# Gated recurrent mixer followed by two-expert mixture-of-experts feed-forward layer

A Trainium2 kernel in raw Bass for eight cores, and a series of changes to it. Each change is traced through the code, then its result is given.

Phase A normalises the input into `xnT`. The tensor engine then runs 128 projection units whose PSUM banks ACT reads with sigmoids and DVE reads in `scan`. The last group of units is interleaved with the first 27 of 32 output tiles, where DVE adds the projection to `xr` and computes router scores, ACT produces `hi`, and `positions` counts the rows per expert. Phase B reuses the phase-A memory: the sync queue streams expert weights through 13 `ring` slots, the gpsimd queue gathers token rows, and the tensor engine runs 512-row expert blocks. Counting semaphores order the queues against each other: `p_a`, `p_o` and `p_1` for tensor work, `a_g`, `v_u`, `v_add` and `v_tab` for reads of PSUM, and one semaphore per DMA buffer slot or group of slots.

## The inputs

The reference program's inputs, by name, type and shape, before any split over the cores:

~~~text
L0_attn_x: float32 [8, 4096, 1024]
L0_attn_ls_scale: float32 [512]
L0_attn_rs_scale: float32 [512]
L0_attn_split_scale: float32 [1024]
L0_attn_Wk: float32 [1024, 2048]
L0_attn_Wugg: float32 [1024, 6144]
L0_attn_Wout: float32 [2048, 1024]
L0_ffn_Wr: float32 [1024, 4]
L0_ffn_br: float32 [4]
L0_ffn_W1: float32 [4, 1024, 4096]
L0_ffn_b1: float32 [4, 4096]
L0_ffn_W2: float32 [4, 4096, 1024]
L0_ffn_b2: float32 [4, 1024]
~~~

## The kernel

This version passes the check below. Parts that the changes do not touch are left out, as marked.

~~~python
import contextlib
import numpy as np
import concourse.bass as bass
import concourse.mybir as mybir
from concourse.bass_utils import run_bass_kernel_spmd
F32 = mybir.dt.float32
BF16 = mybir.dt.bfloat16
I32 = mybir.dt.int32
AF = mybir.ActivationFunctionType
ALU = mybir.AluOpType
AX = mybir.AxisListType
D = 1024
S = 4096
STN = 2048
DFF = 4096
NE = 4
T = 512
MT = 4
KC = 8
NG = 4
NCH = S // T
NT = S // 128
JF = 32
NFULL = 2 * S // T - NE + 1
NMORE = NE - 1
NB = NFULL + NE + NMORE
CAP = S + T
NSLOT = NE * CAP
PAD = S
R = 13
LN_EPS = 1e-5
RMS_EPS = 1e-8
SEMS = ("l_c l_b1v l_x0 l_x1 l_x2 l_x3 l_x4 l_x5 l_x6 l_x7 l_wa0 l_wa1 l_wa2 l_wa3 l_wx l_wo l_wrb l_tini st_o0 st_o1 st_o2 st_o3 l_om0 l_om1 "
# ... lines 34 to 39 left out
LAG = 5
LATE = 16
FIRST = 3
JPOS = 12
JEXP = 8
def block_order():
    order = [("full", q) for q in range(NFULL - NE)]
    for e in range(NE):
        order += [("end", e), ("full", NFULL - NE + e)]
    return order + [("full", NFULL + q) for q in range(NMORE)]
ORDER = block_order()
NQ = NFULL + NMORE
def entry(b):
    kind, k = ORDER[b]
    return k if kind == "full" else NQ + k
def unit_order():
    units = []
    for g in range(NG):
        if g in (0, NG - 1):
            units += [(g, c, jj) for c in range(NCH) for jj in range(4)]
        else:
            units += [(g, c, jj) for h in range(2) for jj in range(4) for c in range(4 * h, 4 * h + 4)]
    return units
UNITS = unit_order()
NU = len(UNITS)
LAST = {(g, jj): i for i, (g, c, jj) in enumerate(UNITS)}
def tensor_order():
    seq = []
    for i, (g, c, jj) in enumerate(UNITS):
        seq.append(("P", i))
        if g == 0 and c + 1 < NCH:
            seq += [("T", c + 1, f) for f in ((0,), (1,), (2, 3), ())[jj]]
        if i == 30:
            seq.append(("B", 0))
        if g == NG - 1:
            seq += out_order(i - (NU - 32) - LAG)
    for t in range(32 - LAG, NT):
        seq += out_order(t)
    return seq + [("R", NCH - 1)]
def out_order(t):
    if t < 0:
        return []
    return [("O", t)] + ([("R", t // 4 - 1)] if t % 4 == 2 and t >= 4 else [])
def bank_order(seq):
    bank, before, last, n = {}, {}, {}, 0
    for what in seq:
        for w in {"P": range(4), "R": range(1)}.get(what[0], ()):
            key = what + (w,)
            if what[0] == "R":
                b = 5
            else:
                n = (n + 1) % (6 if what[1] < NU - 32 else 5)
                b = n
            bank[key] = b
            before[key] = last.get(b)
            last[b] = key
    return bank, before
SEQ = tensor_order()
BANK, BEFORE = bank_order(SEQ)
class Own:
    def __init__(self, eng, sem):
        self.eng, self.sem, self.n, self.at = eng, sem, {}, None
    def wait(self):
        if self.at is not None:
            self.eng.wait_ge(self.sem[self.at], self.n[self.at])
    def inc(self, instr, name, by=1):
        instr.then_inc(self.sem[name], by)
        self.n[name] = self.n.get(name, 0) + by
        self.at = name
def gate_value(i, w):
    return 3 * i + {0: 1, 2: 2, 3: 3}[w]
def build_program():
    nc = bass.Bass("TRN2", target_bir_lowering=False)
    x_in = nc.dram_tensor("x_in", [S, D], F32, kind="ExternalInput").ap()
    ls_in = nc.dram_tensor("ls_scale", [512], F32, kind="ExternalInput").ap()
    rs_in = nc.dram_tensor("rs_scale", [512], F32, kind="ExternalInput").ap()
    sp_in = nc.dram_tensor("split_scale", [D], F32, kind="ExternalInput").ap()
    wk_in = nc.dram_tensor("Wk", [D, STN], F32, kind="ExternalInput").ap()
    wugg_in = nc.dram_tensor("Wugg", [D, 3 * STN], F32, kind="ExternalInput").ap()
    wout_in = nc.dram_tensor("Wout", [STN, D], F32, kind="ExternalInput").ap()
    wr_in = nc.dram_tensor("Wr", [D, NE], F32, kind="ExternalInput").ap()
    br_in = nc.dram_tensor("br", [NE], F32, kind="ExternalInput").ap()
    w1_in = nc.dram_tensor("W1", [NE, D, DFF], F32, kind="ExternalInput").ap()
    b1_in = nc.dram_tensor("b1", [NE, DFF], F32, kind="ExternalInput").ap()
    w2_in = nc.dram_tensor("W2", [NE, DFF, D], F32, kind="ExternalInput").ap()
    b2_in = nc.dram_tensor("b2", [NE, D], F32, kind="ExternalInput").ap()
    y_out = nc.dram_tensor("y_out", [S, D], F32, kind="ExternalOutput").ap()
    sW1 = nc.dram_tensor("sW1", [NE, 8, 128, KC, 512], BF16, kind="Internal").ap()
    sW2 = nc.dram_tensor("sW2", [NE, 8, 128, 8, 512], BF16, kind="Internal").ap()
    souts = nc.dram_tensor("souts", [NCH, 128, 12, T], BF16, kind="Internal").ap()
    sxn2 = nc.dram_tensor("sxn2", [S, D], BF16, kind="Internal").ap()
    stab = nc.dram_tensor("stab", [NSLOT, 2], I32, kind="Internal").ap()
# ... lines 132 to 139 left out
    with contextlib.ExitStack() as stack:
        E = stack.enter_context
        idb = E(nc.sbuf_tensor("idb", [128, 128], BF16))
        tri = E(nc.sbuf_tensor("tri", [128, 128], BF16))
        ones = E(nc.sbuf_tensor("ones", [128, 128], BF16))
        sc_sb = E(nc.sbuf_tensor("sc_sb", [128, KC], F32))
        cst = E(nc.sbuf_tensor("cst", [128, 2], F32))
        brb = E(nc.sbuf_tensor("brb", [128, NE], F32))
        iuv = E(nc.sbuf_tensor("iuv", [128, NE, NE], I32))
        eoff = E(nc.sbuf_tensor("eoff", [128, 16], F32))
        ids = E(nc.sbuf_tensor("ids", [128, NT], I32))
        hcar = E(nc.sbuf_tensor("hcar", [128, 16], F32))
        bnb = E(nc.sbuf_tensor("bnb", [128, MT, 2, 6], F32))
        mv = E(nc.sbuf_tensor("mv", [128, MT, 2, 2], F32))
        st4 = E(nc.sbuf_tensor("st4", [128, 2, MT], F32))
        tt = E(nc.sbuf_tensor("tt", [128, 12], F32))
        ln = E(nc.sbuf_tensor("ln", [128, 12], F32))
        sq = E(nc.sbuf_tensor("sq", [128, 12], F32))
        g8 = E(nc.sbuf_tensor("g8", [128, MT, 2], F32))
        m1 = E(nc.sbuf_tensor("m1", [128, NT], F32))
        aa = E(nc.sbuf_tensor("aa", [128, NT], F32))
        bb = E(nc.sbuf_tensor("bb", [128, NT], F32))
        nm8 = E(nc.sbuf_tensor("nm8", [128, MT, 2], F32))
        sm = E(nc.sbuf_tensor("sm", [128, NT, 2], F32))
        m2n = E(nc.sbuf_tensor("m2n", [128, NT], F32))
        ssq = E(nc.sbuf_tensor("ssq", [128, NT], F32))
        brd = E(nc.sbuf_tensor("brd", [128, NE], F32))
        lnv2 = E(nc.sbuf_tensor("lnv2", [128, NT], F32))
        r2 = E(nc.sbuf_tensor("r2", [128, NT], F32))
        nb2 = E(nc.sbuf_tensor("nb2", [128, NT], F32))
        lraw = E(nc.sbuf_tensor("lraw", [128, NT, NE], F32))
        lg = E(nc.sbuf_tensor("lg", [128, MT, NE], F32))
        mx = E(nc.sbuf_tensor("mx", [128, MT], F32))
        ex = E(nc.sbuf_tensor("ex", [128, MT, NE], F32))
        gt = E(nc.sbuf_tensor("gt", [128, 2, MT, NE, NE], F32))
        lu = E(nc.sbuf_tensor("lu", [128, 2, NE, NE], F32))
        win = E(nc.sbuf_tensor("win", [128, MT, NE], F32))
        fs = E(nc.sbuf_tensor("fs", [128, 2, MT, NE], F32))
        mkb = E(nc.sbuf_tensor("mkb", [128, MT, NE], BF16))
        cm = E(nc.sbuf_tensor("cm", [128, NE], F32))
        cms = E(nc.sbuf_tensor("cms", [128, NE], F32))
        cmf = E(nc.sbuf_tensor("cmf", [128, NE], BF16))
        wn = E(nc.sbuf_tensor("wn", [128, MT, NE], F32))
        s2 = E(nc.sbuf_tensor("s2", [128, MT], F32))
        slot = E(nc.sbuf_tensor("slot", [128, MT, NE], F32))
        sel = E(nc.sbuf_tensor("sel", [128, 2, MT, NE], F32))
        tabr = E(nc.sbuf_tensor("tabr", [128, 2, 2, MT, 2], I32))
        sidx = E(nc.sbuf_tensor("sidx", [128, 2, 2, MT], I32))
        cmb = E(nc.sbuf_tensor("cmb", [128, NE], BF16))
        cnt = E(nc.sbuf_tensor("cnt", [128, NE], F32))
        p4 = E(nc.sbuf_tensor("p4", [128, MT], F32))
        few = E(nc.sbuf_tensor("few", [128, NE], F32))
        fe = E(nc.sbuf_tensor("fe", [128, 2], F32))
        oh = E(nc.sbuf_tensor("oh", [128, NE], F32))
        kt = E(nc.sbuf_tensor("kt", [128, NE, 8], F32))
        ktg = E(nc.sbuf_tensor("ktg", [128, NE, 8], F32))
        kb = E(nc.sbuf_tensor("kb", [128, NE], F32))
        cb = E(nc.sbuf_tensor("cb", [128, NE], F32))
        bio = E(nc.sbuf_tensor("bio", [128, NQ], F32))
        sch = E(nc.sbuf_tensor("sch", [128, 4, NB], F32))
        pcol = E(nc.sbuf_tensor("pcol", [128, 1], F32))
        schi = E(nc.sbuf_tensor("schi", [128, NQ], I32))
        rem = E(nc.sbuf_tensor("rem", [128, MT, NE], F32))
        dcnt = E(nc.sbuf_tensor("dcnt", [128, NE], F32))
        rti = E(nc.sbuf_tensor("rti", [128, NE + NMORE], I32))
        tix = E(nc.sbuf_tensor("tix", [128, NB, MT], I32))
        b1s = E(nc.sbuf_tensor("b1s", [128, 128], F32))
        b1c = E(nc.sbuf_tensor("b1c", [128, 2, JF], F32))
        tabc = E(nc.sbuf_tensor("tabc", [128, NB, MT, 2], I32))
        phase_a = contextlib.ExitStack()
        A = phase_a.enter_context
        xnT = A(nc.sbuf_tensor("xnT", [128, NCH, KC, T], BF16))
        wa = A(nc.sbuf_tensor("wa", [128, 4, KC, 4, 128], BF16))
        ktile = A(nc.sbuf_tensor("ktile", [128, 2, T + 1], F32))
        ut = A(nc.sbuf_tensor("ut", [128, 2, T], F32))
        hneg = A(nc.sbuf_tensor("hneg", [128, 2, T], F32))
        gob = A(nc.sbuf_tensor("gob", [128, 2, T], BF16))
        ost = A(nc.sbuf_tensor("ost", [128, 4, T], BF16))
        early = contextlib.ExitStack()
        xl = early.enter_context(nc.sbuf_tensor("xl", [128, 8, D], F32))
        xn1 = early.enter_context(nc.sbuf_tensor("xn1", [128, 8, D], BF16))
        idf = early.enter_context(nc.sbuf_tensor("idf", [128, 128], F32))
        b1v = early.enter_context(nc.sbuf_tensor("b1v", [128, 128], F32))
        iii = early.enter_context(nc.sbuf_tensor("iii", [128, 128], I32))
        tini = early.enter_context(nc.sbuf_tensor("tini", [128, NSLOT // 128, 2], I32))
        lsrs = early.enter_context(nc.sbuf_tensor("lsrs", [128, 2, KC], F32))
        early.close()
        late = contextlib.ExitStack()
        wout = late.enter_context(nc.sbuf_tensor("wout", [128, 16, D], BF16))
        wrd = late.enter_context(nc.sbuf_tensor("wrd", [128, NE - 1, D], F32))
        xr = late.enter_context(nc.sbuf_tensor("xr", [128, MT, D], F32))
        om0 = late.enter_context(nc.sbuf_tensor("om0", [128, 16, T], BF16))
        hi = late.enter_context(nc.sbuf_tensor("hi", [128, 2, D], BF16))
        junk = late.enter_context(nc.sbuf_tensor("junk", [128, D], BF16))
        junk2 = late.enter_context(nc.sbuf_tensor("junk2", [128, D], BF16))
        late.close()
        phase_a.close()
        acc = E(nc.sbuf_tensor("acc", [128, MT, D], F32))
        xg = E(nc.sbuf_tensor("xg", [128, MT, D], BF16))
        xT = E(nc.sbuf_tensor("xT", [128, KC, T], BF16))
        ring_x = E(nc.sbuf_tensor("ring_x", [128, 4, 4096], BF16))
        ring_a = E(nc.sbuf_tensor("ring_a", [128, 4, 4096], BF16))
        b2b = E(nc.sbuf_tensor("b2b", [128, 2, D], F32))
        ring_s = E(nc.sbuf_tensor("ring_s", [128, 5136], BF16))
        h1 = E(nc.sbuf_tensor("h1", [128, JF, T], BF16))
        ring_w = E(nc.sbuf_tensor("ring_w", [128, 6144], BF16))
        yg = E(nc.sbuf_tensor("yg", [128, MT, D], F32))
        ring_o = E(nc.sbuf_tensor("ring_o", [128, 2, 4096], BF16))
        ring_j = E(nc.sbuf_tensor("ring_j", [128, 4096], BF16))
        ring = ([ring_x[:, i, :] for i in range(4)] + [ring_a[:, i, :] for i in range(4)]
                + [ring_s[:, 0:4096], ring_o[:, 0, :], ring_o[:, 1, :], ring_w[:, 0:4096], ring_j[:]])
        pb = [E(nc.psum_tensor(f"pb{i}", [128, 512], F32)) for i in range(8)]
        pbb = [pb[i][:].bitcast(BF16) for i in range(8)]
        sem = {n: E(nc.semaphore(n)) for n in SEMS}
        om1 = xnT[:, 0:2].rearrange("p c k t -> p (c k) t")
        wax = om0[:].rearrange("p k t -> p (k t)").rearrange("p (s k w c) -> p s k w c", s=2, w=4, c=128)
        def om(c, k):
            return om0[:, k, :] if c % 2 == 0 else om1[:, (k + 4) % 16, :]
        def weights(g, c, jj):
            if g == 1 and jj < 2:
                return wax[:, jj]
            if (g, c, jj) == (NG - 1, 0, 3):
                return wax[:, 0]
            return wa[:, jj]
        wrraw = xr[:].rearrange("p m d -> p (m d)").rearrange("p (d e) -> p d e", e=NE)
        def conv(gp, k):
            e, i = k // 16, k % 16
            if i < 8:
                gp.dma_start(out=sW1[e, i], in_=w1_p[e][:, :, i * 512:(i + 1) * 512]).then_inc(sem[f"cv{e}"], 16)
            else:
                h, g = (i - 8) // 4, (i - 8) % 4
                gp.dma_start(out=sW2[e, i - 8], in_=w2_p[e, h, g]).then_inc(sem[f"cv{e}"], 16)
        def sync_program(sp):
            def load_x(t):
                if t >= 8:
                    sp.wait_ge(sem["a_x1"], t - 7)
                    if t < 12:
                        sp.wait_ge(sem["v_x1"], t - 7)
                sp.dma_start(out=xl[:, t % 8, :], in_=x_t[t]).then_inc(sem[f"l_x{t % 8}"], 16)
# ... lines 279 to 295 left out
            def load_wr():
                sp.wait_ge(sem["a_x1"], NT)
                sp.wait_ge(sem["p_t1"], 4 * NCH)
                sp.wait_ge(sem["l_tini"], 16)
                sp.wait_ge(sem["p_b1"], 1)
                sp.dma_start(out=xr[:].rearrange("p m d -> p (m d)"),
                             in_=wr_in.rearrange("d e -> (d e)")[None, :].broadcast_to([128, D * NE])
                             ).then_inc(sem["l_wrb"], 16)
            def store_outs(i):
                g, c, jj = UNITS[i]
                sp.wait_ge(sem["v_o"], i + 1)
                sp.dma_start(out=souts[c][:, 4 * g + jj, :], in_=ost[:, i % 4, :]).then_inc(sem[f"st_o{i % 4}"], 16)
            def load_om(c):
                if c == 0:
                    sp.wait_ge(sem["p_a"], 4 * (NU - 28))
                elif c == 1:
                    sp.wait_ge(sem["p_a"], 4 * (NU - 24))
                else:
                    sp.wait_ge(sem["p_o"], 4 * (c - 1))
                for k in range(4):
                    sp.wait_ge(sem[f"st_o{k}"], 16 * (NU - 32) // 4)
                for k in (0, 4, 8):
                    sp.dma_start(out=om0[:, k:k + 4, :] if c % 2 == 0 else om1[:, k + 4:k + 8, :],
                                 in_=souts[c][:, k:k + 4, :]).then_inc(sem[f"l_om{c % 2}"], 16)
            for i, (g, c, jj) in enumerate(UNITS):
# ... lines 321 to 326 left out
                if g < NG - 1:
                    store_outs(i)
            for c in range(NCH):
                load_om(c)
            sp.wait_ge(sem["v_first"], 1)
            sp.wait_ge(sem["a_b1"], 1)
            sp.wait_ge(sem["v_o"], NU)
            def load_biases(b, e):
                sp.dma_start(out=b1c[:, b % 2, :], in_=b1s[:, e * JF:(e + 1) * JF]).then_inc(sem["l_b1"], 16)
                sp.dma_start(out=b2b[:, b % 2, :],
                             in_=b2_in[e][None, :].broadcast_to([128, D])).then_inc(sem["l_b2"], 16)
            def load_piece(b, i, e):
                n = 16 * b + i
                if n >= R:
                    wait_piece_used(sp, n - R)
                elif n < 8:
                    sp.wait_ge(sem["p_a"], 4 * NU)
                elif n == 9:
                    sp.wait_ge(sem["p_o"], 4 * (NCH - 1))
                elif n == 11:
                    sp.wait_ge(sem["v_dot"], NT)
                elif n == 12:
                    sp.wait_ge(sem["a_hi"], NT)
                    for k in range(2):
                        sp.wait_ge(sem[f"st_h{k}"], 16 * NT // 2)
                src = sW1[e, i] if i < 8 else sW2[e, i - 8]
                sp.dma_start(out=ring[n % R], in_=src.rearrange("p k c -> p (k c)")
                             ).then_inc(sem[f"l_r{n % R}"], 16)
            def block_weights(b):
# ... lines 356 to 359 left out
                if kind == "end":
                    expert_weights(b, k)
                    return
                with sp.register(f"e{b}") as r:
                    sp.reg_load(r, schi[0:1, k:k + 1])
# ... lines 365 to 367 left out
            def expert_weights(b, e):
                sp.wait_ge(sem[f"cv{e}"], 16 * 16)
                load_biases(b, e)
                for i in range(16):
                    load_piece(b, i, e)
            each_block(sp, block_weights)
        def each_block(eng, body):
            body(0)
            eng.wait_ge(sem["v_sched"], 1)
            used = [eng.alloc_register(f"{eng.engine.name}_used{k}") for k in range(NMORE)]
            for k in range(NMORE):
                eng.reg_load(used[k], rti[0:1, NE + k:NE + k + 1])
            for b in range(1, NB - NMORE):
                body(b)
            more_blocks(eng, body, used)
        def more_blocks(eng, body, used):
            b = NB - len(used)
            with eng.If_ne(used[0], 0):
                body(b)
                if len(used) > 1:
                    more_blocks(eng, body, used[1:])
        def wait_piece_used(eng, n):
            b, i = n // 16, n % 16
            if i < 8:
                eng.wait_ge(sem["p_1"], JF * b + 4 * i + 4)
            else:
                h, g = (i - 8) // 4, (i - 8) % 4
                if g < 3:
                    eng.wait_ge(sem["p_2p"], 6 * b + 3 * h + g + 1)
                else:
                    eng.wait_ge(sem["p_2"], 8 * b + 4 * h + 4)
        def gpsimd_program(gp):
# ... lines 400 to 415 left out
            def load_wa(g, jj, to, s):
                j = 4 * g + jj
                col = slice(j * 128, (j + 1) * 128)
                gp.dma_start(out=to[:, :, 0, :], in_=wugg_p[:, :, 1, col]).then_inc(s, 16)
                gp.dma_start(out=to[:, :, 1, :], in_=wugg_p[:, :, 0, col]).then_inc(s, 16)
                gp.dma_start(out=to[:, :, 2, :], in_=wk_p[:, :, col]).then_inc(s, 16)
                gp.dma_start(out=to[:, :, 3, :], in_=wugg_p[:, :, 2, col]).then_inc(s, 16)
            def load_group(g, jj):
                load_wa(g, jj, weights(g, 1, jj), sem[f"l_wa{jj}"])
            def scatter_table(c):
                gp.wait_ge(sem["v_tab"], c + 1)
                if c == 0:
                    gp.wait_ge(sem["l_tini"], 16)
                for k in range(2):
                    for m in range(MT):
                        gp.indirect_dma_start(
                            out=stab, out_offset=bass.IndirectOffsetOnAxis(ap=sidx[:, c % 2, k, m:m + 1], axis=0),
                            in_=tabr[:, c % 2, k, m, :], in_offset=None,
                            bounds_check=slot_end, oob_is_err=False).then_inc(sem[f"st_t{c % 2}"], 16)
            load_group(0, 0)
            gp.wait_ge(sem["l_x3"], 16)
            for jj in range(1, 4):
                load_group(0, jj)
            n_conv = 0
            for i, (g, c, jj) in enumerate(UNITS):
                if i in (12, 18):
                    gp.wait_ge(sem["p_a"], 4 * (i + 1))
                    load_group(1, (i - 12) // 6)
                if i in (44, 48):
                    gp.wait_ge(sem["p_a"], 4 * (i + 1))
                    load_group(2, (i - 44) // 4)
                if g + 1 < NG and i == LAST[g, jj] and not (g < 2 and jj < 2):
                    gp.wait_ge(sem["p_a"], 4 * (i + 1))
                    load_group(g + 1, jj)
# ... lines 450 to 455 left out
                    gp.wait_ge(sem["a_x1"], NT)
                    gp.dma_start(out=wout[:, 4 * k:4 * k + 4, :],
                                 in_=wout_p[:, 4 * k:4 * k + 4, :]).then_inc(sem["l_wo"], 16)
                if i >= 2 and i % 2 == 0 and n_conv < 64 - LATE:
                    gp.wait_ge(sem["p_a"], 4 * (i + 1))
                    conv(gp, n_conv)
                    n_conv += 1
            def load_xr(t):
                if t == 0:
                    gp.wait_ge(sem["v_wr"], 1)
                if t >= 4:
                    gp.wait_ge(sem[f"st_y{t % 4}"], 16 * (t // 4))
                    gp.wait_ge(sem["v_dot"], t - 3)
                    gp.wait_ge(sem["a_hi"], t - 3)
                gp.dma_start(out=xr[:, t % 4, :], in_=x_t[t]).then_inc(sem[f"l_xr{t % 4}"], 16)
            def store_y(t):
                gp.wait_ge(sem["v_add"], t + 1)
                gp.dma_start(out=y_t[t], in_=xr[:, t % 4, :]).then_inc(sem[f"st_y{t % 4}"], 16)
            def store_hi(t):
                gp.wait_ge(sem["a_hi"], t + 1)
                gp.dma_start(out=xn2_t[t], in_=hi[:, t % 2, :]).then_inc(sem[f"st_h{t % 2}"], 16)
            def gather_tab(b):
                if b == 0:
                    gp.wait_ge(sem["v_first"], 1)
                    for i in range(2):
                        gp.wait_ge(sem[f"st_t{i}"], 16 * 8 * (FIRST + 1) // 2)
                if b == 1:
                    gp.wait_ge(sem["v_sched"], 1)
                    for i in range(2):
                        gp.wait_ge(sem[f"st_t{i}"], 16 * 8 * NCH // 2)
                for m in range(MT):
                    gp.indirect_dma_start(
                        out=tabc[:, b, m, :], out_offset=None, in_=stab,
                        in_offset=bass.IndirectOffsetOnAxis(ap=tix[:, entry(b), m:m + 1], axis=0),
                        bounds_check=slot_end, oob_is_err=False).then_inc(sem[f"l_id{b % 2}"], 16)
            def gather_x(b):
                if b == 0:
                    gp.wait_ge(sem["p_a"], 4 * (NU - 32 + 4 * 3))
                    for i in range(2):
                        gp.wait_ge(sem[f"st_h{i}"], 16 * 2 * (FIRST + 1))
                else:
                    gp.wait_ge(sem["p_x"], 4 * b)
                if b == 1:
                    for i in range(2):
                        gp.wait_ge(sem[f"st_h{i}"], 16 * NT // 2)
                gp.wait_ge(sem[f"l_id{b % 2}"], 64 * (b // 2 + 1))
                rows, end = (sxn2, row_end) if b > 0 else (sxn2[0:T * (FIRST + 1)], first_end)
                for m in range(MT):
                    gp.indirect_dma_start(
                        out=xg[:, m, :], out_offset=None, in_=rows,
                        in_offset=bass.IndirectOffsetOnAxis(ap=tabc[:, b, m, 0:1], axis=0),
                        bounds_check=end, oob_is_err=False).then_inc(sem["l_xg"], 16)
            for t in range(3):
                load_xr(t)
            for t in range(NT):
                if t >= 1:
                    store_hi(t - 1)
                if t + 3 < NT:
                    load_xr(t + 3)
                store_y(t)
                if t % 4 == 3 and t >= 4:
                    scatter_table(t // 4 - 1)
                if t == 4 * (FIRST + 2) + 4:
                    gather_tab(0)
                if t == 4 * (FIRST + 2) + 5:
                    gather_x(0)
            store_hi(NT - 1)
            def gather_y(b):
                for m in range(MT):
                    gp.indirect_dma_start(
                        out=yg[:, m, :], out_offset=None, in_=y_out,
                        in_offset=bass.IndirectOffsetOnAxis(ap=tabc[:, b, m, 0:1], axis=0),
                        bounds_check=row_end, oob_is_err=False).then_inc(sem["l_yg"], 16)
# ... lines 529 to 540 left out
            for i in range(4):
                gp.wait_ge(sem[f"st_y{i}"], 16 * NT // 4)
            gp.wait_ge(sem["v_dot"], NT)
            gather_y(0)
            scatter_table(NCH - 1)
            gather_tab(1)
            gather_x(1)
            def block_rows(b):
                if b >= 1:
                    gather_y(b)
                if b + 2 < NB:
                    gather_tab(b + 2)
                if b < LATE // 4:
                    for k in range(4):
                        conv(gp, 64 - LATE + 4 * b + k)
                if b + 2 < NB:
                    gather_x(b + 2)
# ... lines 558 to 560 left out
        def vector_program(dv):
            own = Own(dv, sem)
            def op(instr, name="v_own"):
                own.inc(instr, name)
                own.wait()
# ... lines 566 to 579 left out
            def set_scales():
                dv.wait_ge(sem["l_c"], 64)
                op(dv.tensor_sub(brd[:], brb[:], brb[:, 0:1].broadcast_to([128, NE])))
                op(dv.tensor_mul(sc_sb[:], lsrs[:, 0, :], lsrs[:, 1, :]), "v_set")
            def apply1_right(m):
                op(dv.tensor_scalar(xn1[:, m, 512:1024], xl[:, m, 512:1024], g8[:, m, 1:2], nm8[:, m, 1:2],
                                    ALU.mult, ALU.add), "v_x1")
            def evict_x1_odd(f):
                dv.wait_ge(sem["p_t1"], f + 1)
                for k in range(2):
                    kc = 2 * f + k
                    op(dv.tensor_scalar(xnT[:, 0, kc, :], pbb[6 + f % 2][:, k * 512:(k + 1) * 512],
                                        sc_sb[:, kc:kc + 1], None, ALU.mult), "v_f")
            def ln1_stats(c, m):
                t = 4 * c + m
                dv.wait_ge(sem[f"l_x{t % 8}"], 16 * (t // 8 + 1))
                for h in range(2):
                    op(dv.bn_stats(bnb[:, m, h, :], xl[:, t % 8, h * 512:(h + 1) * 512]))
                for h in range(2):
                    op(dv.bn_aggr(mv[:, m, h, :], bnb[:, m, h, :]))
# ... lines 600 to 629 left out
            def scan(i):
                g, c, jj = UNITS[i]
                b = i % 2
                dv.wait_ge(sem["p_a"], 4 * i + 2)
                dv.wait_ge(sem["a_g"], gate_value(i, 0))
                op(dv.tensor_mul(ut[:, b, :], pb[BANK["P", i, 1]][:, 0:512], ut[:, b, :]), "v_u")
                dv.wait_ge(sem["a_g"], gate_value(i, 2))
                op(dv.scalar_tensor_tensor(ut[:, b, :], ktile[:, b, 1:T + 1], 1.0, ut[:, b, :],
                                           ALU.subtract, ALU.mult))
                h0 = hcar[:, 0:1] if c == 0 else hcar[:, 1 + jj:2 + jj]
                op(dv.tensor_tensor_scan(hneg[:, b, :], ktile[:, b, 0:T], ut[:, b, :], h0, ALU.mult, ALU.add))
                op(dv.tensor_mul(hcar[:, 1 + jj:2 + jj], hneg[:, b, T - 1:T], ktile[:, b, T:T + 1]))
                dv.wait_ge(sem["a_g"], gate_value(i, 3))
                to = ost[:, i % 4, :]
                if g == NG - 1:
                    to = om(c, 12 + jj)
                    if jj == 0:
                        if c >= 2:
                            dv.wait_ge(sem["p_o"], 4 * (c - 1))
                        else:
                            dv.wait_ge(sem["p_a"], 4 * (NU - 32 + 4 * c))
                elif i >= 4:
                    dv.wait_ge(sem[f"st_o{i % 4}"], 16 * (i // 4))
                op(dv.scalar_tensor_tensor(to, hneg[:, b, :], -1.0, gob[:, b, :], ALU.mult, ALU.mult),
                   "v_o")
            def router_weights():
                dv.wait_ge(sem["l_wrb"], 16)
                for e in range(1, NE):
                    op(dv.tensor_sub(wrd[:, e - 1, :], wrraw[:, :, e], wrraw[:, :, 0]),
                       "v_wr" if e == NE - 1 else "v_own")
            def ln2_sums(t):
                m = t % 4
                dv.wait_ge(sem["a_base"], t + 1)
                dv.wait_ge(sem["p_o"], t + 1)
                for h in range(2):
                    op(dv.scalar_tensor_tensor(xr[:, m, h * 512:(h + 1) * 512], pb[6 + h][:, 0:512], 1.0,
                                               xr[:, m, h * 512:(h + 1) * 512], ALU.mult, ALU.add,
                                               accum_out=sm[:, t, h:h + 1]), "v_add" if h == 1 else "v_own")
                op(dv.tensor_scalar(m2n[:, t:t + 1], sm[:, t, 0:1], sm[:, t, 1:2], -1.0 / D, ALU.add, ALU.mult),
                   "v_m2")
            def ln2_dots(t):
                for e in range(1, NE):
                    op(dv.scalar_tensor_tensor(junk[:], xr[:, t % 4, :], m2n[:, t:t + 1], wrd[:, e - 1, :],
                                               ALU.add, ALU.mult, accum_out=lraw[:, t, e:e + 1]),
                       "v_dot" if e == NE - 1 else "v_own")
            def route_masks(c):
# ... lines 676 to 689 left out
                op(dv.tensor_copy(cmb[:], cm[:]))
                op(dv.tensor_single_scalar(mkb[:], win[:], 1.5, ALU.is_gt), "v_own" if c == NCH - 1 else "v_mk")
                op(dv.tensor_sub(fs[:, 1], mkb[:], fs[:, 0]))
                op(dv.reduce_sum(cms[:], mkb[:].rearrange("p m e -> p e m"), axis=AX.X))
                op(dv.tensor_add(cm[:], cm[:], cms[:]))
                if c == NCH - 1:
                    op(dv.tensor_copy(cmf[:], cm[:]), "v_mk")
            def route_rows(c):
# ... lines 698 to 717 left out
            def first_block(bank):
                op(dv.tensor_single_scalar(few[:], bank[:, 16:20], float(T), ALU.is_lt))
                op(dv.scalar_tensor_tensor(fe[:, 0:1], few[:, 1:2], 1.0, few[:, 0:1], ALU.add, ALU.mult))
                op(dv.tensor_copy(schi[:, 0:1], fe[:, 0:1]))
                op(dv.tensor_single_scalar(fe[:, 1:2], fe[:, 0:1], float(CAP), ALU.mult))
                op(dv.tensor_scalar(tix[:, 0, :], p4[:], fe[:, 1:2], None, ALU.add), "v_first")
                op(dv.tensor_scalar(oh[:], bio[:, 1:1 + NE], fe[:, 0:1], None, ALU.is_equal))
# ... lines 725 to 772 left out
            def out_rows(t):
                ln2_sums(t)
                ln2_dots(t)
                if t >= 4 and t % 4 == 0:
                    route_masks(t // 4 - 1)
                if t >= 4 and t % 4 == 3:
                    route_rows(t // 4 - 1)
# ... lines 780 to 791 left out
            def evict_x(b):
                base = 4 - 4 * (b % 2) if b > 0 else 0
                for f in range(4):
                    dv.wait_ge(sem["p_x"], 4 * b + f + 1)
                    op(dv.tensor_copy(xT[:, 2 * f:2 * f + 2, :],
                                      pbb[base + f][:, 0:1024].rearrange("p (k t) -> p k t", k=2)), "v_xT")
            for t in range(NT - LAG, NT):
                out_rows(t)
                if t == NT - 4:
                    dv.wait_ge(sem["p_a"], 4 * NU)
                    evict_x(0)
            route_masks(NCH - 1)
# ... lines 804 to 834 left out
        def scalar_program(ac):
            own = Own(ac, sem)
            def op(instr, name="a_own", by=1):
                own.inc(instr, name, by)
                own.wait()
            def ln1_roots(c):
                ac.wait_ge(sem["v_st"], c + 1)
                if c >= 1:
                    ac.wait_ge(sem["v_g8"], c)
                op(ac.activation(ln[:, 0:8], tt[:, 0:8], AF.Ln))
                op(ac.activation(ln[:, 8:12], tt[:, 8:12], AF.Ln, scale=0.5, bias=cst[:, 0:1]))
                op(ac.activation(sq[:, 0:8], ln[:, 0:8], AF.Exp, scale=0.5))
                op(ac.activation(sq[:, 8:12], ln[:, 8:12], AF.Exp, scale=-0.5), "a_r1")
            def evict_x1(c, f):
                ac.wait_ge(sem["p_t1"], 4 * c + f + 1)
                ac.wait_ge(sem["v_set"], 10)
                for k in range(2):
                    kc = 2 * f + k
                    op(ac.activation(xnT[:, c, kc, :], pbb[6 + f % 2][:, k * 512:(k + 1) * 512],
                                     AF.Copy, scale=sc_sb[:, kc:kc + 1]), "a_f", 1 if c > 0 else 2)
# ... lines 855 to 863 left out
            def gates(i):
# ... lines 865 to 869 left out
                for w in (0, 2, 3):
                    ac.wait_ge(sem["p_a"], 4 * i + w + 1)
                    dst = {0: ut[:, b, :], 2: ktile[:, b, 1:T + 1], 3: gob[:, b, :]}[w]
                    op(ac.activation(dst, pb[BANK["P", i, w]][:, 0:512], AF.Sigmoid), "a_g")
            def residual(t):
                ac.wait_ge(sem[f"l_xr{t % 4}"], 16 * (t // 4 + 1))
                op(ac.activation(xr[:, t % 4, :], xr[:, t % 4, :], AF.Identity,
                                 bias=bb[:, t:t + 1], scale=aa[:, t:t + 1]), "a_base")
            def norm2(t):
                ac.wait_ge(sem["v_m2"], t + 1)
                op(ac.activation(junk2[:], xr[:, t % 4, :], AF.Square, bias=m2n[:, t:t + 1],
                                 accum_out=ssq[:, t:t + 1]))
                op(ac.activation(lnv2[:, t:t + 1], ssq[:, t:t + 1], AF.Ln, scale=1.0 / D, bias=cst[:, 0:1]))
                op(ac.activation(r2[:, t:t + 1], lnv2[:, t:t + 1], AF.Exp, scale=-0.5), "a_r2")
                op(ac.activation(nb2[:, t:t + 1], m2n[:, t:t + 1], AF.Copy, scale=r2[:, t:t + 1]))
                if t >= 2:
                    ac.wait_ge(sem[f"st_h{t % 2}"], 16 * (t // 2))
                op(ac.activation(hi[:, t % 2, :], xr[:, t % 4, :], AF.Identity,
                                 bias=nb2[:, t:t + 1], scale=r2[:, t:t + 1]), "a_hi")
            def exps(c):
                ac.wait_ge(sem["v_mx"], c + 1)
                op(ac.activation(ex[:], ex[:], AF.Exp), "a_ex")
            for c in range(2):
# ... lines 893 to 898 left out
            def out_rows(t):
                if t + 1 < NT:
                    residual(t + 1)
                if t >= 1:
                    norm2(t - 1)
                if t >= 4 and t % 4 == 1:
                    exps(t // 4 - 1)
            for i, (g, c, jj) in enumerate(UNITS):
                gates(i)
                if g == 0:
                    if c + 1 < NCH:
                        for f in ((0,), (1,), (2, 3), ())[jj]:
                            evict_x1(c + 1, f)
                    if c + 2 < NCH:
                        if jj == 0:
                            ln1_roots(c + 2)
# ... lines 915 to 926 left out
            def block_gelus(b):
                base = 4 * (b % 2)
                ac.wait_ge(sem["l_b1"], 16 * (b + 1))
                if b == 0:
                    ac.wait_ge(sem["p_o"], NT)
                for j in range(JF):
                    if b == 0 and j == JEXP:
                        exps(NCH - 1)
                    ac.wait_ge(sem["p_1"], JF * b + j + 1)
                    ac.activation(h1[:, j, :], pb[base + j % 4][:, 0:512], AF.Gelu,
                                  bias=b1c[:, b % 2, j:j + 1]).then_inc(sem["a_ge"], 1)
            each_block(ac, block_gelus)
        def tensor_program(pe):
# ... lines 940 to 956 left out
            def wait_bank(*use):
                was = BEFORE[use]
                if was is None:
                    return
                if was[0] == "R":
                    pe.wait_ge(sem["v_tab"], was[1] + 1)
                elif was[2] == 1:
                    pe.wait_ge(sem["v_u"], was[1] + 1)
                else:
                    pe.wait_ge(sem["a_g"], gate_value(was[1], was[2]))
            def projections(i):
                g, c, jj = UNITS[i]
                if g == 0 and jj == 0:
                    pe.wait_ge(sem["a_f"], 8 * (c + 1))
                    pe.wait_ge(sem["v_f"], 4)
                if (g, c, jj) == (NG - 1, 0, 3):
                    pe.wait_ge(sem["l_wx"], 64)
                elif c == 0 or (g, c, jj) == (NG - 1, 1, 3):
                    pe.wait_ge(sem[f"l_wa{jj}"], 64 * (g + 1))
                for w in range(4):
                    wait_bank("P", i, w)
                    for kc in range(KC):
                        mm = pe.matmul(pb[BANK["P", i, w]][:, 0:512], lhsT=weights(g, c, jj)[:, kc, w, :], rhs=xnT[:, c, kc, :],
                                       start=(kc == 0), stop=(kc == KC - 1))
                    mm.then_inc(sem["p_a"], 1)
            def out_projection(t):
                c, m = t // MT, t % MT
                if m == 0:
                    pe.wait_ge(sem[f"l_om{c % 2}"], 48 * (c // 2 + 1))
                    pe.wait_ge(sem["v_o"], NU - 32 + 4 * (c + 1))
                if t == 0:
                    pe.wait_ge(sem["a_b1"], 1)
                    pe.wait_ge(sem["l_wo"], 64)
                if t >= 1:
                    pe.wait_ge(sem["v_add"], t)
                for k in range(16):
                    for h in range(2):
                        i = pe.matmul(pb[6 + h][:, 0:512], lhsT=om(c, k)[:, m * 128:(m + 1) * 128],
                                      rhs=wout[:, k, h * 512:(h + 1) * 512], start=(k == 0), stop=(k == 15))
                i.then_inc(sem["p_o"], 1)
            def positions(c):
                bank = pb[BANK["R", c, 0]]
                wait_bank("R", c, 0)
                pe.wait_ge(sem["v_mk"], c + 1)
                pe.matmul(bank[:, 0:16], lhsT=tri[:], rhs=mkb[:].rearrange("p m e -> p (m e)"), start=True, stop=False)
                for m in range(MT - 1):
                    pe.matmul(bank[:, NE * (m + 1):16], lhsT=ones[:],
                              rhs=mkb[:, m:m + 1, :].broadcast_to([128, MT - 1 - m, NE]), start=False, stop=False)
                i = pe.matmul(bank[:, 0:16], lhsT=ones[:], rhs=cmb[:].unsqueeze(1).broadcast_to([128, MT, NE]),
                              start=False, stop=True)
                if c == FIRST + 1:
                    i = pe.matmul(bank[:, 16:20], lhsT=ones[:], rhs=cmb[:], start=True, stop=True)
                if c == NCH - 1:
                    i = pe.matmul(bank[:, 16:20], lhsT=ones[:], rhs=cmf[:], start=True, stop=True)
                i.then_inc(sem["p_pos"], 1)
            def transposes2(b):
                base = 4 - 4 * (b % 2) if b > 0 else 0
                if b == 0:
                    pe.wait_ge(sem["a_g"], 3 * NU)
                    pe.wait_ge(sem["v_u"], NU)
                pe.wait_ge(sem["l_xg"], 64 * (b + 1))
                for f in range(4):
# ... lines 1019 to 1025 left out
            for f in range(4):
                transposes1(0, f)
            for what in SEQ:
                if what[0] == "P":
                    projections(what[1])
                elif what[0] == "T":
# ... lines 1032 to 1036 left out
                elif what[0] == "B":
                    pe.wait_ge(sem["l_b1v"], 16)
                    pe.wait_ge(sem["a_f"], 8 * NCH)
                    pe.transpose(pb[6][:, 0:128], b1v[:], idf[:]).then_inc(sem["p_b1"], 1)
                elif what[1] < NCH - 1:
                    positions(what[1])
            def landed(n):
                pe.wait_ge(sem[f"l_r{n % R}"], 16 * (n // R + 1))
            def expert_block(b, r):
                base = 4 * (b % 2)
                oth = 4 - base
                for j in range(JF):
# ... lines 1049 to 1055 left out
                    for kc in range(KC):
                        col = kc * 512 + (j % 4) * 128
                        i = pe.matmul(pb[base + j % 4][:, 0:r * 128], lhsT=ring[n % R][:, col:col + 128],
                                      rhs=xT[:, kc, 0:r * 128], start=(kc == 0), stop=(kc == KC - 1))
                    i.then_inc(sem["p_1"], 1)
                if b == 0:
                    pe.wait_ge(sem["v_add"], NT)
                    pe.wait_ge(sem["v_tab"], NCH)
                    pe.wait_ge(sem["v_sched"], 1)
                if b >= 1:
# ... lines 1066 to 1128 left out
_CACHE = {}
def _get_program():
    if "nc" not in _CACHE:
        _CACHE["nc"] = build_program()
    return _CACHE["nc"]
def kernel(L0_attn_x, L0_attn_ls_scale, L0_attn_rs_scale, L0_attn_split_scale,
# ... lines 1135 to 1137 left out
    B = x.shape[0]
# ... lines 1139 to 1157 left out
~~~

## The check

Each version is built for the chip and then run in the instruction-level simulator with its race detector on. The run must end, and the outputs must be finite and agree with the reference within bounds. A version can fail by a data race (a PSUM bank conflict among them), a semaphore race, a deadlock, NaN or inf, wrong values, a read of memory that it has not written, or a refusal by the build. The simulator fills memory that was never written with NaN and refuses most reads of bytes that still belong to an earlier tile.

## Change 1, to the kernel above

~~~diff
--- before.py
+++ after.py
@@ -339,13 +339,15 @@
                 n = 16 * b + i
                 if n >= R:
                     wait_piece_used(sp, n - R)
-                elif n < 8:
+                elif n < 2:
                     sp.wait_ge(sem["p_a"], 4 * NU)
-                elif n == 9:
-                    sp.wait_ge(sem["p_o"], 4 * (NCH - 1))
-                elif n == 11:
+                elif n < 7:
+                    sp.wait_ge(sem["p_o"], NT - 6 + n)
+                else:
+                    sp.wait_ge(sem["p_1"], 4 * (n - 6))
+                if n == 11:
                     sp.wait_ge(sem["v_dot"], NT)
-                elif n == 12:
+                if n == 12:
                     sp.wait_ge(sem["a_hi"], NT)
                     for k in range(2):
                         sp.wait_ge(sem[f"st_h{k}"], 16 * NT // 2)
~~~

The change re-gates the first use of the `ring` slots in `load_piece`: pieces 2 to 6 wait on `p_o`, pieces 7 to 12 wait on `p_1`, and pieces 11 and 12 keep their extra waits. Two things are to be checked: whether every `p_1` count awaited can be reached from pieces already issued, and whether each slot's earlier phase-A readers have finished under the new waits.

`wait_piece_used` counts four `p_1` increments per W1 piece, so `p_1` stands at 4k once pieces 0 to k - 1 have been used. Under `4 * (n - 6)` piece 7 waits for 4 and piece 12 for 24, so piece n needs only pieces 0 to n - 7, all issued earlier on the sync queue. Pieces 2 to 6 wait for `p_o` 28 to 32, and the tensor engine runs the 32 output tiles of `SEQ` before the expert blocks. Every count can be reached.

Slots 0 to 3 lie under `xnT` chunks 4 to 7 and slots 4 to 7 under `wa`. Projections read both, and piece 0 has waited for `p_a` 512 on this same queue. Slot 8 lies under the end of `ut`, `hneg`, `gob` and part of `ost`, released by the earlier `v_o` 128 and `st_o` waits. Slots 9 and 10 are `om0`, released by `p_o` 32 at piece 6. Slot 11 is `wrd`, read until `v_dot` 32. Slot 12 holds `hi`, `junk` and `junk2`, released by that wait, `a_hi` 32 and `st_h` 256.

Verdict: it passes the check.

Result: the version passed the check.

## Change 2, on top of change 1

This one passes the check and is taken as given; a later change starts from it.

~~~diff
--- before.py
+++ after.py
@@ -75,18 +75,20 @@
             seq += out_order(i - (NU - 32) - LAG)
     for t in range(32 - LAG, NT):
         seq += out_order(t)
-    return seq + [("R", NCH - 1)]
+    return seq + [("R", NCH - 2), ("R", NCH - 1)]
 def out_order(t):
     if t < 0:
         return []
-    return [("O", t)] + ([("R", t // 4 - 1)] if t % 4 == 2 and t >= 4 else [])
+    return [("O", t)] + ([("R", t // 4 - 1)] if t % 4 == 2 and 4 <= t < NT - 2 else [])
+def out_bank(t):
+    return 4 if t in (NT - 3, NT - 1) else 6
 def bank_order(seq):
     bank, before, last, n = {}, {}, {}, 0
     for what in seq:
         for w in {"P": range(4), "R": range(1)}.get(what[0], ()):
             key = what + (w,)
             if what[0] == "R":
-                b = 5
+                b = 6 if what[1] == NCH - 2 else 5
             else:
                 n = (n + 1) % (6 if what[1] < NU - 32 else 5)
                 b = n
@@ -470,12 +472,6 @@
                     gp.wait_ge(sem["v_dot"], t - 3)
                     gp.wait_ge(sem["a_hi"], t - 3)
                 gp.dma_start(out=xr[:, t % 4, :], in_=x_t[t]).then_inc(sem[f"l_xr{t % 4}"], 16)
-            def store_y(t):
-                gp.wait_ge(sem["v_add"], t + 1)
-                gp.dma_start(out=y_t[t], in_=xr[:, t % 4, :]).then_inc(sem[f"st_y{t % 4}"], 16)
-            def store_hi(t):
-                gp.wait_ge(sem["a_hi"], t + 1)
-                gp.dma_start(out=xn2_t[t], in_=hi[:, t % 2, :]).then_inc(sem[f"st_h{t % 2}"], 16)
             def gather_tab(b):
                 if b == 0:
                     gp.wait_ge(sem["v_first"], 1)
@@ -510,18 +506,15 @@
             for t in range(3):
                 load_xr(t)
             for t in range(NT):
-                if t >= 1:
-                    store_hi(t - 1)
                 if t + 3 < NT:
                     load_xr(t + 3)
-                store_y(t)
-                if t % 4 == 3 and t >= 4:
-                    scatter_table(t // 4 - 1)
-                if t == 4 * (FIRST + 2) + 4:
+                if t == 4 * (FIRST + 3):
                     gather_tab(0)
-                if t == 4 * (FIRST + 2) + 5:
+                if t % 4 == 0 and t >= 8:
+                    scatter_table(t // 4 - 2)
+                if t == 4 * (FIRST + 3) + 1:
                     gather_x(0)
-            store_hi(NT - 1)
+            scatter_table(NCH - 2)
             def gather_y(b):
                 for m in range(MT):
                     gp.indirect_dma_start(
@@ -543,6 +536,7 @@
             for i in range(4):
                 gp.wait_ge(sem[f"st_y{i}"], 16 * NT // 4)
             gp.wait_ge(sem["v_dot"], NT)
+            gp.wait_ge(sem["a_hi"], NT)
             gather_y(0)
             scatter_table(NCH - 1)
             gather_tab(1)
@@ -664,7 +658,7 @@
                 dv.wait_ge(sem["a_base"], t + 1)
                 dv.wait_ge(sem["p_o"], t + 1)
                 for h in range(2):
-                    op(dv.scalar_tensor_tensor(xr[:, m, h * 512:(h + 1) * 512], pb[6 + h][:, 0:512], 1.0,
+                    op(dv.scalar_tensor_tensor(xr[:, m, h * 512:(h + 1) * 512], pb[out_bank(t) + h][:, 0:512], 1.0,
                                                xr[:, m, h * 512:(h + 1) * 512], ALU.mult, ALU.add,
                                                accum_out=sm[:, t, h:h + 1]), "v_add" if h == 1 else "v_own")
                 op(dv.tensor_scalar(m2n[:, t:t + 1], sm[:, t, 0:1], sm[:, t, 1:2], -1.0 / D, ALU.add, ALU.mult),
@@ -879,6 +873,7 @@
                                  bias=bb[:, t:t + 1], scale=aa[:, t:t + 1]), "a_base")
             def norm2(t):
                 ac.wait_ge(sem["v_m2"], t + 1)
+                ac.dma_start(out=y_t[t], in_=xr[:, t % 4, :]).then_inc(sem[f"st_y{t % 4}"], 16)
                 op(ac.activation(junk2[:], xr[:, t % 4, :], AF.Square, bias=m2n[:, t:t + 1],
                                  accum_out=ssq[:, t:t + 1]))
                 op(ac.activation(lnv2[:, t:t + 1], ssq[:, t:t + 1], AF.Ln, scale=1.0 / D, bias=cst[:, 0:1]))
@@ -888,6 +883,7 @@
                     ac.wait_ge(sem[f"st_h{t % 2}"], 16 * (t // 2))
                 op(ac.activation(hi[:, t % 2, :], xr[:, t % 4, :], AF.Identity,
                                  bias=nb2[:, t:t + 1], scale=r2[:, t:t + 1]), "a_hi")
+                ac.dma_start(out=xn2_t[t], in_=hi[:, t % 2, :]).then_inc(sem[f"st_h{t % 2}"], 16)
             def exps(c):
                 ac.wait_ge(sem["v_mx"], c + 1)
                 op(ac.activation(ex[:], ex[:], AF.Exp), "a_ex")
@@ -993,12 +989,14 @@
                     pe.wait_ge(sem["v_add"], t)
                 for k in range(16):
                     for h in range(2):
-                        i = pe.matmul(pb[6 + h][:, 0:512], lhsT=om(c, k)[:, m * 128:(m + 1) * 128],
+                        i = pe.matmul(pb[out_bank(t) + h][:, 0:512], lhsT=om(c, k)[:, m * 128:(m + 1) * 128],
                                       rhs=wout[:, k, h * 512:(h + 1) * 512], start=(k == 0), stop=(k == 15))
                 i.then_inc(sem["p_o"], 1)
             def positions(c):
                 bank = pb[BANK["R", c, 0]]
                 wait_bank("R", c, 0)
+                if c >= NCH - 2:
+                    pe.wait_ge(sem["v_add"], NT - (NCH - 1 - c))
                 pe.wait_ge(sem["v_mk"], c + 1)
                 pe.matmul(bank[:, 0:16], lhsT=tri[:], rhs=mkb[:].rearrange("p m e -> p (m e)"), start=True, stop=False)
                 for m in range(MT - 1):
~~~

## Change 3, on top of change 2

~~~diff
--- before.py
+++ after.py
@@ -985,7 +985,13 @@
                 if t == 0:
                     pe.wait_ge(sem["a_b1"], 1)
                     pe.wait_ge(sem["l_wo"], 64)
-                if t >= 1:
+                if t == NT - 3:
+                    pe.wait_ge(sem["a_g"], 3 * NU)
+                    pe.wait_ge(sem["v_u"], NU)
+                    pe.wait_ge(sem["v_tab"], NCH - 2)
+                elif t >= NT - 2:
+                    pe.wait_ge(sem["v_add"], t - 1)
+                elif t >= 1:
                     pe.wait_ge(sem["v_add"], t)
                 for k in range(16):
                     for h in range(2):
~~~

The change replaces the `v_add` wait of `out_projection` for the last three tiles: tile `NT - 3` waits on `a_g`, `v_u` and `v_tab`, and the last two wait on `v_add` one tile earlier. Two things are to be checked: whether those three waits cover every earlier reader of banks 4 and 5, and whether `v_add` at `t - 1` covers the last reader of the bank pair being rewritten.

Before tile 29, banks 4 and 5 hold projections and counts. The last projection in bank 4 is unit 126 with w = 3, in bank 5 unit 95 with w = 2. ACT reads w = 0, 2 and 3, three `a_g` increments per unit, so `3 * NU` = 384 covers every sigmoid. DVE reads w = 1, one `v_u` per unit, so 128 covers every product. Bank 5 last held the counts of `positions(5)`, and `v_tab` at `NCH - 2` = 6 is the count `wait_bank` uses for them. `route_rows(5)` runs in `out_rows(27)`, which needs only earlier tensor work, so the wait can be met.

`out_bank` gives tiles 28 and 30 banks 6 and 7, tiles 29 and 31 banks 4 and 5. `v_add` rises once per tile, after the second half has been read. Tile 30 waits for `v_add` 29, so `ln2_sums(28)` has finished with banks 6 and 7. Tile 31 waits for 30, so `ln2_sums(29)` has finished with banks 4 and 5. Afterwards `positions(6)` takes bank 6 at `v_add` 31 and `positions(7)` takes bank 5 at 32.

Verdict: it passes the check.

Result: the version passed the check.

## Change 4, to the kernel above

~~~diff
--- before.py
+++ after.py
@@ -877,6 +877,7 @@
                                  bias=bb[:, t:t + 1], scale=aa[:, t:t + 1]), "a_base")
             def norm2(t):
                 ac.wait_ge(sem["v_m2"], t + 1)
+                ac.dma_start(out=y_t[t], in_=xr[:, t % 4, :]).then_inc(sem[f"st_y{t % 4}"], 16)
                 op(ac.activation(junk2[:], xr[:, t % 4, :], AF.Square, bias=m2n[:, t:t + 1],
                                  accum_out=ssq[:, t:t + 1]))
                 op(ac.activation(lnv2[:, t:t + 1], ssq[:, t:t + 1], AF.Ln, scale=1.0 / D, bias=cst[:, 0:1]))
@@ -886,6 +887,7 @@
                     ac.wait_ge(sem[f"st_h{t % 2}"], 16 * (t // 2))
                 op(ac.activation(hi[:, t % 2, :], xr[:, t % 4, :], AF.Identity,
                                  bias=nb2[:, t:t + 1], scale=r2[:, t:t + 1]), "a_hi")
+                ac.dma_start(out=xn2_t[t], in_=hi[:, t % 2, :]).then_inc(sem[f"st_h{t % 2}"], 16)
             def exps(c):
                 ac.wait_ge(sem["v_mx"], c + 1)
                 op(ac.activation(ex[:], ex[:], AF.Exp), "a_ex")
~~~

The change adds to `norm2` a store of `xr` to `y_t` and a store of `hi` to `xn2_t` on the scalar queue, leaving `store_y` and `store_hi` in place. Two things are to be checked: whether the `st_y` counts in `load_xr` guarantee that all reads of the `xr` slot have ended, and whether the `st_h` counts in `norm2` and `gather_x` guarantee that the stores they stand for have landed.

`store_y(t)` adds 16 to `st_y{t % 4}`, and the new ACT store adds 16 more for the same tile. `load_xr(4)` still waits for `st_y0` 16 out of 32, so one store can meet it while the other still reads slot 0. `store_hi(t)` and its new twin likewise add 32 per tile to `st_h{t % 2}`: `gather_x(0)` awaits 128, meant as eight tiles per parity, and four now supply it. Neither place holds.

An earlier collision stands at tile 0, before `load_xr(4)` or `gather_x(0)` matters. `store_y(0)` writes `y_t[0]` from the gpsimd queue after `v_add` 1. `norm2(0)` writes the same rows from the ACT queue after `v_m2` 1. Neither waits on `st_y0`, and the Trainium skill's page "DMA: Bandwidth & Descriptors" gives only a completion semaphore as an order between DMAs.

Both writes carry the same bytes while slot 0 is unchanged, so that overlap alone would not harm a chip. The early refill would: a late store could put tile 4's input into `y_t[0]`.

Verdict: it fails with a data race.

Result: the version failed with a data race.

~~~text
RaceCondition: Single-core race (core 0)
WRITE(y_out) without proper synchronization with prior op WRITE(y_out) that updates st_y0 to 16, but this WRITE only waited on st_y0 >= 0. Both are SDMA packets (numbered per (queue, engine) ring, over the whole run, in the order their producers registered them): prior is packets on SWDGE queue 0 (qPoolDynamic) engines 0,1,2,3,4,5,6,7,8,9,10,11,12,13,14,15 (#124 on engine 0); current is packets on HWDGE queue of Activation (qActDynamicHW) engines 0,1,2,3,4,5,6,7,8,9,10,11,12,13,14,15 (#0 on engine 0): different DMA queues, and nothing but a waited semaphore orders packets across queues. Remedy [cut]
[cut]
~~~
